# A change to a kernel

A Trainium2 kernel in raw Bass. Each change is traced through the code before it is run; then its result is given, and at the end why.

## The inputs

From the reference program:

~~~python
kernel_name = 'mk_vit_tower_cls_d1_tok_img768_r4_08d37b'
~~~

The reference program's inputs, by name, type and shape:

~~~text
x: float32 [16, 3, 96, 96]
cls_tok: float32 [1, 1, 192]
L0_tok_W: float32 [192, 768]
L0_tok_b: float32 [192]
L0_tok_ln_w: float32 [192]
L0_tok_ln_b: float32 [192]
L0_attn_down_W: float32 [192, 96]
L0_attn_down_b: float32 [96]
L0_attn_up_W: float32 [96, 192]
L0_attn_up_b: float32 [192]
L0_attn_f_in_W: float32 [96, 384]
L0_attn_f_conv_w: float32 [192, 4]
L0_attn_f_conv_b: float32 [192]
L0_attn_f_xproj_W: float32 [192, 56]
L0_attn_f_dt_W: float32 [24, 192]
L0_attn_f_dt_b: float32 [192]
L0_attn_f_A_log: float32 [192, 16]
L0_attn_f_D: float32 [192]
L0_attn_f_out_W: float32 [192, 96]
L0_attn_f_ln_g: float32 [96]
L0_attn_f_ln_b: float32 [96]
L0_attn_b_in_W: float32 [96, 384]
L0_attn_b_conv_w: float32 [192, 4]
L0_attn_b_conv_b: float32 [192]
L0_attn_b_xproj_W: float32 [192, 56]
L0_attn_b_dt_W: float32 [24, 192]
L0_attn_b_dt_b: float32 [192]
L0_attn_b_A_log: float32 [192, 16]
L0_attn_b_D: float32 [192]
L0_attn_b_out_W: float32 [192, 96]
L0_attn_b_ln_g: float32 [96]
L0_attn_b_ln_b: float32 [96]
L0_ffn_Wg: float32 [192, 8]
L0_ffn_W1: float32 [8, 192, 1024]
L0_ffn_W2: float32 [8, 512, 192]
~~~

## The kernel

This version passes the check below. Parts that the changes do not touch are left out, as marked.

~~~python
from contextlib import ExitStack
import numpy as np
import concourse.bass as bass
from concourse import mybir
ALU = mybir.AluOpType
ACT = mybir.ActivationFunctionType
AX = mybir.AxisListType
F32 = mybir.dt.float32
BF16 = mybir.dt.bfloat16
F16 = mybir.dt.float16
U32 = mybir.dt.uint32
P = 128
IMAGES, PATCH, SIDE = 16, 16, 6
SEQ = SIDE * SIDE + 1
N = IMAGES * SEQ
HALF = N // 2
TILES = -(-N // P)
NP_ = TILES * P
D = 192
DK = D // 2
PIX = 3 * PATCH * PATCH
PK = PIX // P
BN = 96
DI = 192
CH = 2 * DI
CC = CH // P
NS, TAPS, R = 16, 4, 24
E, TOP, H = 8, 2, 512
CAP = int(1.2 * N / E)
HC = H // P
KSLOTS = E * CAP
# ... lines 32 to 38 stand in the diff
CPAR = C_A + NS
R_TB, R_LW, R_UB, R_G = 0, D, 2 * D, 3 * D
RPAR = R_G + 2 * BN
W_DOWN, W_XS, W_Z, W_UP, W_G = 0, 2 * BN, 2 * BN + CH, 2 * BN + 2 * CH, 2 * BN + 2 * CH + D
W96 = W_G + 2 * E
K_PATCH, K_REAL, K_REV, K_BASE = 0, TILES, 2 * TILES, 2 * TILES + E
KCON = K_BASE + E
XB, XC, XDT = 0, 2 * NS, 4 * NS
XROWS = XDT + 2 * R
def vit_mamba_moe(nc, a):
    with ExitStack() as ctx:
        def sb(name, shape, dt=F32):
            return ctx.enter_context(nc.sbuf_tensor(name, shape, dt))
        def sem(name):
            return ctx.enter_context(nc.semaphore(name))
        xT = sb("xT", [P, PK, NP_])
        tokW = sb("tokW", [P, PK, D])
        chanp = sb("chanp", [P, CC, CPAR])
# ... lines 57 to 62 stand in the diff
        dtw = sb("dtw", [P, CH])
        outw = sb("outw", [P, CC, BN])
        sel = sb("sel", [3 * 2 * NS, SEL, P], BF16)
        ident = sb("ident", [P, P])
        tri = sb("tri", [P, P], BF16)
        ones = sb("ones", [P, P], BF16)
        iota = sb("iota", [P, KSLOTS], F16)
        w1s = [sb(f"w1_{i}", [DK, 2, 2 * H]) for i in range(2)]
        w2s = [sb(f"w2_{i}", [P, HC, D]) for i in range(2)]
        stats = sb("stats", [P, TILES, 2, 6])
        mv = sb("mv", [P, TILES, 2, 2])
        lnv = sb("lnv", [P, TILES, 2])
        rst = sb("rst", [P, TILES, 2])
        nt = sb("nt", [P, TILES, 2])
        h0 = sb("h0", [P, TILES, D])
        zn = sb("zn", [P, TILES, D])
        znT = sb("znT", [DK, 2 * NP_])
        hF = sb("hF", [BN, N])
        hR = sb("hR", [BN, N])
        halfw = sb("halfw", [P, CC, TAPS + 1])
# ... lines 83 to 88 stand in the diff
        ab, ex, lg = xs, th, xc
        xdt = sb("xdt", [P, N])
        bcr = sb("bcr", [4 * NS, N])
        bparts = sb("bparts", [6 * NS, N], BF16)
        cparts = sb("cparts", [6 * NS, N], BF16)
# ... lines 94 to 103 stand in the diff
        bsum = sb("bsum", [BN, 1])
        xfT = znT
        xhi = sb("xhi", [P, TILES, D], F16)
        xlo = sb("xlo", [P, TILES, D], F16)
        xr = sb("xr", [P, TILES, D])
# ... lines 109 to 118 left out
        wts = sb("wts", [P, TOP, TILES])
        psel = sb("psel", [P, TILES, TOP, E])
        pos = sb("pos", [P, TILES, TOP])
        eb = sb("eb", [P, TILES, TOP])
        over = sb("over", [P, TILES, TOP])
# ... lines 124 to 130 stand in the diff
        thg = [dA[i][:, 0:4 * CAP].rearrange("p (q s) -> p q s", q=2) for i in range(2)]
        gt = [dBu[i][:, 0:4 * CAP].rearrange("p (q s) -> p q s", q=2) for i in range(2)]
        act_t = [sb(f"act{i}", [P, HC, 2 * CAP]) for i in range(2)]
        ye = [sb(f"ye{i}", [CAP, TOP, D]) for i in range(2)]
        zrow = sb("zrow", [1, D])
        ybuf = nc.dram_tensor("ybuf", (SLOTS + 1, D), F32, kind="Internal").ap()
        ps = ctx.enter_context(nc.psum_tensor("ps", [P, 8, 512], F32))
        def halves(b):
            return ps[:, b:b + 2, 0:HALF]
        def split(ap):
            return ap.rearrange("p (s c) -> p s c", s=2)
        def img(ap, lo, hi):
            return ap.rearrange("p (i t) -> p i t", t=SEQ)[:, :, lo:hi]
# ... lines 144 to 153 left out
        s_y = sem("embedding_in_psum")
# ... lines 155 to 169 left out
        s_xc = sem("conv_done")
        s_th = sem("tanh_done")
        s_u = sem("u_ready")
        s_zp = sem("z_in_psum")
        s_zth = sem("z_tanh_done")
        s_sz = sem("silu_z_ready")
        s_xp = sem("xproj_in_psum")
        s_xdt = sem("dt_rows_copied")
        s_hi = sem("high_parts")
        s_r1 = sem("first_rests")
        s_mid = sem("middle_parts")
        s_lo = sem("low_parts")
# ... lines 182 to 198 stand in the diff
        s_gate = sem("y_gated")
        s_gr = sem("y_reversed")
        s_o = sem("mixer_out_in_psum")
        s_yn = sem("mixer_normed")
        s_yt = sem("y_transposed")
# ... lines 204 to 220 left out
        s_w = [sem(f"expert_weights{i}") for i in range(2)]
        s_hp = [sem(f"hidden_in_psum{i}") for i in range(2)]
        s_ht = [sem(f"gate_tanh{i}") for i in range(2)]
        s_hg = [sem(f"gate_product{i}") for i in range(2)]
        s_act = [sem(f"hidden_ready{i}") for i in range(2)]
        s_ye = [sem(f"expert_out_in_psum{i}") for i in range(2)]
        s_yec = [sem(f"expert_out_copied{i}") for i in range(2)]
# ... lines 228 to 239 stand in the diff
            sp.dma_start(ident[:], a["ident"]).then_inc(s_id, 16)
            sp.dma_start(xpw[:], a["xpw"]).then_inc(s_xpw, 16)
            sp.dma_start(sel[:], a["sel"]).then_inc(s_sel, 16)
            sp.dma_start(outw[:], a["outw"]).then_inc(s_late, 16)
            sp.dma_start(tri[:], a["tri"]).then_inc(s_route, 16)
            sp.dma_start(ones[:], a["ones"]).then_inc(s_route, 16)
            sp.dma_start(iota[:], a["iota"]).then_inc(s_route, 16)
            for i in range(2):
                sp.dma_start(w1s[i][:], a["W1"][i]).then_inc(s_w[i], 16)
                sp.dma_start(w2s[i][:], a["W2"][i]).then_inc(s_w[i], 16)
            sp.wait_ge(s_zr, 1)
            sp.dma_start(ybuf[SLOTS:SLOTS + 1, :], zrow[:]).then_inc(s_zs, 16)
# ... lines 252 to 254 left out
            with sp.Fori(0, E // 2 - 1) as j:
                for i in range(2):
# ... lines 257 to 260 left out
                    sp.dma_start(w2s[i][:], a["W2"][bass.ds(2 * j + (2 + i), 1)].rearrange("o p k h -> (o p) k h")).then_inc(s_w[i], 16)
            for i in range(2):
                sp.wait_ge(s_yec[i], E // 2 + 1)
                sp.dma_start(yv[E - 2 + i], ye[i][:]).then_inc(s_yst[i], 16)
            for t in range(TILES):
                rows = min(P, N - t * P)
                sp.wait_ge(s_out, t + 1)
                sp.dma_start(a["out"][t * P:t * P + rows, :], back[0:rows, t, 0, :]).then_inc(s_fin, 16)
            sp.wait_ge(s_fin, 16 * TILES)
        @block.gpsimd
        def _(pool):
            nc.gpsimd.memset(dA[0][:], 0.0).then_inc(s_zero, 1)
# ... lines 273 to 288 stand in the diff
                pool.wait_ge(s_yst[i], 16 * (E // 2 + 1))
            for t in range(TILES):
                for k in range(TOP):
# ... lines 292 to 298 stand in the diff
            def link(ins):
                chain[0] += 1
                ins.then_inc(s_a, 1)
                act.wait_ge(s_a, chain[0])
            def log_rstd(n, cols):
                act.wait_ge(s_var, n)
                link(nc.scalar.activation(lnv[:, :, 0:cols], mv[:, :, 0:cols, 1], ACT.Ln))
                nc.scalar.activation(rst[:, :, 0:cols], lnv[:, :, 0:cols], ACT.Exp, scale=-0.5).then_inc(s_rs, 1)
            for k in range(PK):
                act.dma_start(tokW[:, k, :], a["tokW"][:, k, :]).then_inc(s_px[k], 16)
            act.dma_start(rowp[:], a["rowp"].broadcast_to([P, RPAR])).then_inc(s_par, 16)
# ... lines 310 to 319 left out
            nc.scalar.activation(znT[:, 512:1024], ps[0:DK, 6, :], ACT.Copy).then_inc(s_ztc, 1)
            nc.scalar.activation(znT[:, 1024:1280], ps[0:DK, 7, 0:256], ACT.Copy).then_inc(s_ztc, 1)
            act.wait_ge(s_hf, 1)
            nc.scalar.activation(hR[:], hF[:, ::-1], ACT.Copy).then_inc(s_hr, 1)
            act.wait_ge(s_hw, 1)
            for c in range(CC):
                act.wait_ge(s_xs, c + 1)
                link(nc.scalar.activation(split(xs[:, c, :]), halves(2 * c + 2), ACT.Copy))
# ... lines 328 to 371 stand in the diff
            nc.scalar.activation(yT[:, 512:640], ps[0:BN, 4, 0:128], ACT.Identity, bias=bsum[:, 0:1]).then_inc(s_ytc, 1)
            log_rstd(4, 1)
            act.preload_act_table_set("exp_and_others")
            act.wait_ge(s_xt, 3)
            nc.scalar.activation(xfT[:, 512:1024], ps[0:DK, 6, :], ACT.Copy).then_inc(s_xtc, 1)
            nc.scalar.activation(xfT[:, 1024:1280], ps[0:DK, 7, 0:256], ACT.Copy).then_inc(s_xtc, 1)
            nc.scalar.activation(xhi[:], zn[:], ACT.Copy, scale=SPLIT).then_inc(s_xh, 1)
            act.wait_ge(s_m, 1)
            nc.scalar.activation(em[:], dm[:], ACT.Exp).then_inc(s_em, 1)
            act.wait_ge(s_xrr, 1)
            nc.scalar.activation(xlo[:], xr[:], ACT.Copy).then_inc(s_xl, 1)
            for q in range(4):
                act.wait_ge(s_g, 2 * q + 1)
                cols = slice(q * SLOTS // 4, (q + 1) * SLOTS // 4)
                nc.scalar.activation(xgT[:, 0, cols], ps[0:DK, 4 + 2 * (q % 2), 0:SLOTS // 4], ACT.Copy,
# ... lines 387 to 403 stand in the diff
            V = nc.vector
            def link(ins):
                chain[0] += 1
                ins.then_inc(s_v, 1)
                dve.wait_ge(s_v, chain[0])
            def step(ins):
                chain[0] += 1
                ins.then_inc(s_v, 1)
            def settle():
                dve.wait_ge(s_v, chain[0])
            def moments(n, cols, src):
                for t in range(TILES):
                    for d in range(cols):
                        step(V.bn_stats(stats[:, t, d, :], src(t, d)))
                settle()
                for t in range(TILES):
                    for d in range(cols):
                        step(V.bn_aggr(mv[:, t, d, :], stats[:, t, d, :]))
                settle()
                V.tensor_scalar(mv[:, :, 0:cols, 1], mv[:, :, 0:cols, 1], EPS, None, ALU.add).then_inc(s_var, 1)
            def newton(n, cols):
                r, w, v = rst[:, :, 0:cols], nt[:, :, 0:cols], mv[:, :, 0:cols, 1]
# ... lines 426 to 445 stand in the diff
            newton(2, 1)
            for t in range(TILES):
                V.tensor_scalar(zn[:, t, :], h0[:, t, :], mv[:, t, 0, 0:1], rst[:, t, 0:1],
                                ALU.subtract, ALU.mult).then_inc(s_zn, 1)
            dve.wait_ge(s_zn, TILES)
# ... lines 451 to 454 left out
            V.tensor_scalar(halfw[:], chanp[:, :, 0:TAPS + 1], 0.5, None, ALU.mult).then_inc(s_hw, 1)
# ... lines 456 to 460 left out
            for c in range(CC):
                dve.wait_ge(s_xc0, c + 1)
                for k in range(1, TAPS):
                    o = img(xc[:, c, :], k, SEQ)
                    ins = V.scalar_tensor_tensor(o, img(xs[:, c, :], 0, SEQ - k), halfw[:, c, TAPS - 1 - k:TAPS - k], o,
                                                 ALU.mult, ALU.add)
                    if k < TAPS - 1:
                        link(ins)
                    else:
                        ins.then_inc(s_xc, 1)
# ... lines 471 to 521 stand in the diff
            newton(3, 2)
            for t in range(TILES):
                for d in range(2):
                    step(V.tensor_scalar(yn[:, t, d * BN:(d + 1) * BN], o_of(t, d), mv[:, t, d, 0:1], rst[:, t, d:d + 1],
                                         ALU.subtract, ALU.mult))
            settle()
            link(V.tensor_tensor(yn[:], yn[:], rowp[:, None, R_G:R_G + 2 * BN].broadcast_to([P, TILES, 2 * BN]), ALU.mult))
            V.tensor_tensor(yn[:, :, 0:BN], yn[:, :, 0:BN], yn[:, :, BN:2 * BN], ALU.add).then_inc(s_yn, 1)
# ... lines 530 to 546 left out
            for k in range(TOP):
                src = (lgt, lg2)[k]
# ... lines 549 to 582 left out
            for q in range(4):
                dve.wait_ge(s_g, 2 * q + 2)
                cols = slice(q * SLOTS // 4, (q + 1) * SLOTS // 4)
                V.tensor_scalar(xgT[:, 1, cols], ps[0:DK, 5 + 2 * (q % 2), 0:SLOTS // 4], 1.0 / SPLIT, None,
                                ALU.mult).then_inc(s_gc[1], 1)
            for i in range(2):
                dve.sem_inc(s_hg[i], 1)
                dve.sem_inc(s_act[i], 1)
            with dve.Fori(0, E // 2) as j:
                for i in range(2):
                    for s in range(2):
                        dve.wait_ge(s_ht[s], j * 2 + i + 1)
                        V.scalar_tensor_tensor(gt[s][:], thg[s][:], 1.0, ps[:, 2 * s:2 * s + 2, 2 * CAP:4 * CAP],
                                               ALU.add, ALU.mult).then_inc(s_hg[s], 1)
                        dve.wait_ge(s_hg[s], j * 2 + i + 2)
# ... lines 598 to 617 stand in the diff
                for q in range(2 * TILES):
                    k, t = divmod(q, TILES)
                    pe.wait_ge(ready, t + 1 if k == 0 else TILES)
                    last = nc.tensor.transpose(ps[0:DK, 5 + q // 4, (q % 4) * P:(q % 4 + 1) * P],
                                               zn[:, t, k * DK:(k + 1) * DK], ident[:])
                    if q % 4 == 3 or q == 2 * TILES - 1:
                        last.then_inc(done, 1)
# ... lines 625 to 628 left out
            for h in range(2):
                for k in range(2):
                    last = mm(ps[0:BN, h, 0:HALF], w96[:, W_DOWN + k * BN:W_DOWN + (k + 1) * BN],
# ... lines 632 to 634 left out
            def in_proj(col, bank, c, done):
                for lo, hi, src in parts[c]:
                    for h in range(2):
                        last = mm(ps[lo:hi, bank + h, 0:HALF], w96[:, col + c * P + lo:col + c * P + hi],
# ... lines 639 to 651 left out
            for c in range(CC):
                pe.wait_ge(s_u, c + 1)
                for h in range(2):
                    last = mm(ps[0:XROWS, 6 + h, 0:HALF], xpw[:, c, :], u[:, c, h * HALF:(h + 1) * HALF],
                              start=c == 0, stop=c == CC - 1)
            last.then_inc(s_xp, 1)
# ... lines 658 to 664 stand in the diff
                last.then_inc(s_dtp, 1)
            def bcast(bank, parts, idx, done):
                for h in range(2):
                    last = mm(ps[:, bank + h, 0:HALF], sel[:, idx, :].rearrange("p o m -> p (o m)"),
# ... lines 669 to 709 stand in the diff
                mm(of, g[:, 0, rows], outw[:, 0, :], start=True, stop=False)
                mm(of, g[0:64, 1, rows], outw[0:64, 1, :], start=False, stop=True)
                mm(ob, gR[:, 1, rows], outw[:, 2, :], start=True, stop=False)
                mm(ob, gR[64:P, 0, rows], outw[64:P, 1, :], start=False, stop=True).then_inc(s_o, 1)
            pe.wait_ge(s_yn, 1)
            for t in range(TILES):
                nc.tensor.transpose(ps[0:BN, 3 + t // 4, (t % 4) * P:(t % 4 + 1) * P], yn[:, t, 0:BN],
                                    ident[:]).then_inc(s_yt, 1)
# ... lines 718 to 723 left out
            for t in range(TILES):
                for k in range(2):
                    last = mm(ps[:, 4, t * E:(t + 1) * E], xfT[:, k * NP_ + t * P:k * NP_ + (t + 1) * P],
# ... lines 727 to 730 left out
            for t in range(TILES):
                for b in range(t + 1):
                    last = mm(ps[:, 5, t * TOP * E:(t + 1) * TOP * E], tri[:] if b == t else ones[:],
# ... lines 734 to 736 left out
            for q in range(4):
# ... lines 738 to 740 left out
                for k in range(2):
# ... lines 742 to 744 left out
                    for t in range(TILES):
                        for part in (xhi, xlo):
                            last = mm(ps[0:DK, 4 + 2 * (q % 2) + k, 0:SLOTS // 4], part[:, t, k * DK:(k + 1) * DK],
                                      disp[:, t, q * SLOTS // 4:(q + 1) * SLOTS // 4], start=n == 0, stop=n == 2 * TILES - 1)
                            n += 1
                    last.then_inc(s_g, 1)
            for k in range(2):
# ... lines 752 to 779 stand in the diff
    from concourse.bass_utils import run_bass_kernel_spmd
    I = {k: np.asarray(v) for k, v in inputs.items()}
    f32 = np.float32
    def both(name):
        v = np.concatenate([I["L0_attn_f_" + name], I["L0_attn_b_" + name]], axis=0)
        return v.reshape((CC, P) + v.shape[1:]).swapaxes(0, 1)
    x = I["x"].reshape(IMAGES, 3, SIDE, PATCH, SIDE, PATCH).transpose(1, 3, 5, 0, 2, 4).reshape(PIX, IMAGES, SEQ - 1)
    xT = np.zeros((PIX, NP_), f32)
# ... lines 788 to 790 left out
    base[:N].reshape(IMAGES, SEQ, D)[:, 0] = I["cls_tok"].reshape(D)
    chanp = np.concatenate([both("conv_w"), both("conv_b")[..., None], both("dt_b")[..., None], both("D")[..., None],
                            both("A_log")], axis=2)
    rowp = np.concatenate([I["L0_tok_b"], I["L0_tok_ln_w"], I["L0_attn_up_b"], I["L0_attn_f_ln_g"],
                           I["L0_attn_b_ln_g"]])[None]
# ... lines 796 to 801 stand in the diff
    xpw = np.zeros((CH, XROWS), f32)
    dtw = np.zeros((2 * R, CH), f32)
    sel = np.zeros((3, 2, NS, SEL, P), ml_dtypes.bfloat16)
    for d, w in enumerate("fb"):
        xw = I[f"L0_attn_{w}_xproj_W"]
# ... lines 807 to 816 left out
    kcon = np.concatenate([((tok < N) & (tok % SEQ > 0)), tok < N, np.tile(E - np.arange(E), (P, 1)),
                           np.tile(CAP * np.arange(E), (P, 1))], axis=1).astype(f32)
    at = np.arange(P)
    arrays = {
# ... lines 821 to 827 stand in the diff
        "ident": np.eye(P, dtype=f32),
        "tri": (at[:, None] <= at[None, :]).astype(ml_dtypes.bfloat16),
        "ones": np.ones((P, P), ml_dtypes.bfloat16),
        "iota": np.tile(np.arange(KSLOTS), (P, 1)).astype(np.float16),
# ... lines 832 to 842 left out
~~~

## The check

Each version is built for the chip and then run in the instruction-level simulator with its race detector on. The run must end, and the outputs must be finite and agree with the reference within bounds. A version can fail by a data race, a semaphore race, a deadlock, NaN or inf, wrong values, a read of memory that it has not written, or a refusal by the build. The simulator fills memory that was never written with NaN and refuses most reads of bytes that still belong to an earlier tile.

## Change 1, to the kernel above

~~~diff
--- before.py
+++ after.py
@@ -32,7 +32,7 @@
 SLOTS = TOP * KSLOTS
 EPS = 1e-5
 SPLIT = 1024.0
-PAIRS = NS // 2
+QUADS = NS // 4
 SEL = CC * NS
 DROP = 4096.0
 C_W, C_B, C_DTB, C_D, C_A = 0, TAPS, TAPS + 1, TAPS + 2, TAPS + 3
@@ -57,6 +57,7 @@
         rowp = sb("rowp", [P, RPAR])
         base = sb("base", [P, TILES, D])
         kcon = sb("kcon", [P, KCON])
+        brow = sb("brow", [1, NP_ + D])
         col96 = sb("col96", [BN, 3])
         w96 = sb("w96", [BN, W96])
         xpw = sb("xpw", [P, CC, XROWS])
@@ -83,6 +84,8 @@
         xs = sb("xs", [P, CC, N])
         xc = sb("xc", [P, CC, N])
         th = sb("th", [P, CC, N])
+        pix = xT[:].rearrange("p k n -> p (k n)")
+        zs = pix[:, 0:CC * N].rearrange("p (c n) -> p c n", c=CC)
         sz = sb("sz", [P, CC, N])
         mix = sb("mix", [P, 4, CC, N])
         u, uD, dt, du = (mix[:, i] for i in range(4))
@@ -94,10 +97,11 @@
         negA = sb("negA", [P, CC * NS])
         dA = [sb(f"dA{i}", [P, N]) for i in range(2)]
         Bs = [sb(f"Bs{i}", [P, N]) for i in range(2)]
-        dBu = [sb(f"dBu{i}", [P, N]) for i in range(2)]
+        dBu = [sb(f"dBu{i}", [P, N])[:] for i in range(2)] + [pix[:, (CC + i) * N:(CC + i + 1) * N] for i in range(2)]
         hs = [sb(f"hs{i}", [P, N]) for i in range(2)]
         hc = [sb(f"hc{i}", [P, N]) for i in range(2)]
-        g = sb("g", [P, CC, NP_])
+        g = sb("g", [P, 2, NP_])
+        ysb = xc[:, 0, :]
         gR = xs[:].rearrange("p c n -> p (c n)")[:, 0:2 * NP_].rearrange("p (c n) -> p c n", c=2)
         yn = zn
         yT = sb("yT", [BN, NP_])
@@ -124,7 +128,7 @@
         slot = sb("slot", [P, TILES, TOP])
         row = sb("row", [P, TILES, TOP])
         rowu = sb("rowu", [P, TILES, TOP], U32)
-        disp = xT[:].rearrange("p k n -> p (k n)").bitcast(BF16)[:, 0:TILES * SLOTS].rearrange("p (t s) -> p t s", t=TILES)
+        disp = pix.bitcast(BF16)[:, 0:TILES * SLOTS].rearrange("p (t s) -> p t s", t=TILES)
         flat = mix[:].rearrange("p a c n -> p (a c n)")
         xgT = flat[0:DK, 0:2 * SLOTS].rearrange("p (k s) -> p k s", k=2)
         back = flat[:, 2 * CC * N:2 * CC * N + TILES * TOP * D].rearrange("p (t k d) -> p t k d", t=TILES, k=TOP)
@@ -182,17 +186,24 @@
         s_dtp = sem("dt_in_psum")
         s_ab = sem("abs_done")
         s_lg = sem("log_done")
-        s_mxz = sem("relu_done")
+        s_relu = sem("relu_done")
+        s_dt = sem("dt_ready")
+        s_midc = sem("middle_part_of_C")
+        s_loc = sem("low_part_of_C")
         s_du = sem("du_ready")
         s_aexp = sem("A_exponential")
         s_nA = sem("negA_ready")
         s_zero = sem("borders_zeroed")
         s_uD = sem("uD_ready")
+        s_zs = sem("z_copied")
+        s_szh = sem("z_times_tanh")
+        s_ysb = sem("y_copied")
+        s_brow = sem("bias_row_loaded")
         s_B = [sem(f"B_in_psum{i}") for i in range(2)]
         s_C = [sem(f"C_in_psum{i}") for i in range(2)]
         s_Bs = [sem(f"B_copied{i}") for i in range(2)]
         s_dA = [sem(f"dA_ready{i}") for i in range(2)]
-        s_dbu = [sem(f"dBu_ready{i}") for i in range(2)]
+        s_dbu = [sem(f"dBu_ready{i}") for i in range(4)]
         s_scan = [sem(f"scan_done{i}") for i in range(2)]
         s_hc = [sem(f"hC_ready{i}") for i in range(2)]
         s_acc = [sem(f"hC_summed{i}") for i in range(2)]
@@ -228,12 +239,13 @@
         s_yst = [sem(f"expert_out_stored{i}") for i in range(2)]
         s_zs = sem("zero_row_stored")
         s_zr = sem("zero_row_ready")
-        s_back = sem("rows_gathered")
+        s_back = [sem(f"rows_gathered{t}") for t in range(TILES)]
         s_out = sem("result_ready")
         s_fin = sem("result_stored")
         block = ctx.enter_context(nc.Block())
         @block.sync
         def _(sp):
+            sp.dma_start(brow[:], a["brow"]).then_inc(s_brow, 16)
             for k in range(PK):
                 sp.dma_start(xT[:, k, :], a["xT"][:, k, :]).then_inc(s_px[k], 16)
             sp.dma_start(base[:], a["base"]).then_inc(s_par, 16)
@@ -273,16 +285,43 @@
             nc.gpsimd.memset(dA[1][:], 0.0).then_inc(s_zero, 1)
             nc.gpsimd.memset(g[:, :, N:], 0.0).then_inc(s_zero, 1)
             nc.gpsimd.memset(zrow[:], 0.0).then_inc(s_zr, 1)
-            for i in range(2):
+            for c in range(CC):
+                pool.wait_ge(s_u, c + 1)
+                nc.gpsimd.tensor_scalar(uD[:, c, :], u[:, c, :], chanp[:, c, C_D:C_D + 1], None, ALU.mult).then_inc(s_uD, 1)
+            pool.wait_ge(s_r1, 2)
+            pool.wait_ge(s_uD, CC)
+            nc.gpsimd.tensor_copy(cparts[2 * NS:4 * NS, :], bcr[XC:XDT, :]).then_inc(s_midc, 1)
+            pool.wait_ge(s_midc, 1)
+            nc.gpsimd.tensor_tensor(cparts[4 * NS:6 * NS, :], bcr[XC:XDT, :], cparts[2 * NS:4 * NS, :], ALU.subtract).then_inc(s_loc, 1)
+            pool.wait_ge(s_loc, 1)
+            for c in range(CC):
+                pool.wait_ge(s_zth, c + 1)
+                nc.gpsimd.tensor_tensor(sz[:, c, :], sz[:, c, :], zs[:, c, :], ALU.mult).then_inc(s_szh, 1)
+                pool.wait_ge(s_szh, c + 1)
+                nc.gpsimd.tensor_tensor(sz[:, c, :], sz[:, c, :], zs[:, c, :], ALU.add).then_inc(s_sz, 1)
+            def pool_quad(c, q):
+                for i in range(4):
+                    pool.wait_ge(s_Bs[i % 2], q * 2 + (c * 8 + i // 2 + 1))
+                    nc.gpsimd.tensor_tensor(dBu[i], du[:, c, :], Bs[i % 2][:], ALU.mult).then_inc(s_dbu[i], 1)
+            for i in range(4):
                 pool.sem_inc(s_dbu[i], 1)
-            pool.wait_ge(s_du, CC)
-            nc.gpsimd.memset(gR[:, :, N:], 0.0).then_inc(s_zero, 1)
-            for c in range(CC):
-                with pool.Fori(0, PAIRS) as p:
-                    for i in range(2):
-                        pool.wait_ge(s_Bs[i], c * PAIRS + p + 1)
-                        pool.wait_ge(s_scan[i], p + (c * PAIRS + 1))
-                        nc.gpsimd.tensor_tensor(dBu[i][:], du[:, c, :], Bs[i][:], ALU.mult).then_inc(s_dbu[i], 1)
+            for c in range(CC):
+                pool.wait_ge(s_du, c + 1)
+                if c == 0:
+                    with pool.Fori(0, QUADS) as q:
+                        pool_quad(c, q)
+                    pool.wait_ge(s_lg, CC)
+                    nc.gpsimd.memset(gR[:, :, N:], 0.0).then_inc(s_zero, 1)
+                else:
+                    with pool.Fori(0, QUADS - 1) as q:
+                        pool_quad(c, q)
+                    pool.wait_ge(s_ysb, c)
+                    if c == 1:
+                        nc.gpsimd.tensor_tensor(g[:, 0, 0:N], ysb, sz[:, 0, :], ALU.mult).then_inc(s_gate, 1)
+                    else:
+                        nc.gpsimd.tensor_tensor(g[:, 1, 0:N], ysb, sz[:, 1, :], ALU.mult).then_inc(s_gate, 1)
+                        nc.gpsimd.tensor_tensor(gR[:, 0, 0:N][:, ::-1], ysb, sz[:, 1, :], ALU.mult).then_inc(s_gate, 1)
+                    pool_quad(c, QUADS - 1)
             pool.wait_ge(s_row, 1)
             pool.wait_ge(s_zs, 16)
             for i in range(2):
@@ -292,7 +331,7 @@
                     pool.indirect_dma_start(
                         out=back[:, t, k, :], out_offset=None, in_=ybuf,
                         in_offset=bass.IndirectOffsetOnAxis(ap=rowu[:, t, k:k + 1], axis=0)
-                    ).then_inc(s_back, 16)
+                    ).then_inc(s_back[t], 16)
         @block.scalar
         def _(act):
             chain = [0]
@@ -328,44 +367,57 @@
                 nc.scalar.activation(xc[:, c, :], xs[:, c, :], ACT.Identity, bias=halfw[:, c, TAPS:TAPS + 1],
                                      scale=halfw[:, c, TAPS - 1:TAPS]).then_inc(s_xc0, 1)
             for c in range(CC):
-                act.wait_ge(s_zp, c + 1)
-                nc.scalar.activation(split(sz[:, c, :]), halves(2 * c), ACT.Tanh, scale=0.5).then_inc(s_zth, 1)
                 act.wait_ge(s_xc, c + 1)
                 nc.scalar.activation(th[:, c, :], xc[:, c, :], ACT.Tanh).then_inc(s_th, 1)
+                act.wait_ge(s_zp, c + 1)
+                nc.scalar.activation(split(sz[:, c, :]), halves(2 * c), ACT.Tanh, scale=0.5)
+                nc.scalar.activation(split(zs[:, c, :]), halves(2 * c), ACT.Copy).then_inc(s_zth, 1)
             act.preload_act_table_set("natural_log_exp_and_others")
             nc.scalar.activation(negA[:].rearrange("p (c n) -> p c n", c=CC), chanp[:, :, C_A:C_A + NS], ACT.Exp).then_inc(s_aexp, 1)
             act.wait_ge(s_xp, 1)
             nc.scalar.activation(split(xdt[XDT:XROWS, :]), ps[XDT:XROWS, 6:8, 0:HALF], ACT.Copy).then_inc(s_xdt, 1)
             nc.scalar.activation(split(bparts[2 * NS:4 * NS, :]), ps[XB:XC, 6:8, 0:HALF], ACT.Copy).then_inc(s_hi, 1)
             nc.scalar.activation(split(cparts[0:2 * NS, :]), ps[XC:XDT, 6:8, 0:HALF], ACT.Copy).then_inc(s_hi, 1)
-            act.wait_ge(s_r1, 1)
-            nc.scalar.activation(bparts[0:2 * NS, :], bcr[XB:XC, :], ACT.Copy).then_inc(s_mid, 1)
-            act.wait_ge(s_r1, 2)
-            nc.scalar.activation(cparts[2 * NS:4 * NS, :], bcr[XC:XDT, :], ACT.Copy).then_inc(s_mid, 1)
             for c in range(CC):
                 act.wait_ge(s_dtp, c + 1)
-                link(nc.scalar.activation(split(ab[:, c, :]), halves(2 * c), ACT.Abs, bias=chanp[:, c, C_DTB:C_DTB + 1]))
-                s_ab_here = nc.scalar.activation(ex[:, c, :], ab[:, c, :], ACT.Exp, scale=-1.0)
-                s_ab_here.then_inc(s_ab, 1)
+                nc.scalar.activation(split(ab[:, c, :]), halves(2 * c), ACT.Abs, bias=chanp[:, c, C_DTB:C_DTB + 1]).then_inc(s_ab, 1)
+                if c == 0:
+                    act.wait_ge(s_r1, 1)
+                    nc.scalar.activation(bparts[0:2 * NS, :], bcr[XB:XC, :], ACT.Copy).then_inc(s_mid, 1)
+            for c in range(CC):
                 act.wait_ge(s_ab, c + 1)
+                link(nc.scalar.activation(ex[:, c, :], ab[:, c, :], ACT.Exp, scale=-1.0))
                 nc.scalar.activation(lg[:, c, :], ex[:, c, :], ACT.Ln, bias=1.0).then_inc(s_lg, 1)
             act.wait_ge(s_zero, 3)
             act.wait_ge(s_nA, 1)
-            act.wait_ge(s_du, CC)
-            with act.Fori(0, CC) as c:
-                with act.Fori(0, PAIRS) as p:
-                    for i in range(2):
-                        act.wait_ge(s_scan[i], c * PAIRS + p + 1)
-                        dtc = dt[:, bass.ds(c, 1), :].rearrange("p o n -> p (o n)")
-                        nc.scalar.activation(img(dA[i][:], 1, SEQ), img(dtc, 1, SEQ), ACT.Exp,
-                                             scale=negA[:, bass.ds(c * NS + p * 2 + i, 1)]).then_inc(s_dA[i], 1)
-                        act.wait_ge(s_B[i], c * PAIRS + p + 1)
-                        act.wait_ge(s_dbu[i], c * PAIRS + p + 1)
-                        nc.scalar.activation(split(Bs[i][:]), halves(2), ACT.Copy).then_inc(s_Bs[i], 1)
-            for c in range(1, CC):
-                lo = 64 if c == 1 else 0
-                act.wait_ge(s_gate, c + 1)
-                nc.scalar.activation(gR[lo:P, c - 1, 0:N], g[lo:P, c, N - 1::-1], ACT.Copy).then_inc(s_gr, 1)
+            def copy_b(slot, uses):
+                act.wait_ge(s_B[slot], uses)
+                nc.scalar.activation(split(Bs[slot][:]), halves(2), ACT.Copy).then_inc(s_Bs[slot], 1)
+            def act_quad(c, q, copies, mid=None):
+                for i in range(4):
+                    act.wait_ge(s_scan[i % 2], q * 2 + (c * 8 + i // 2 + 1))
+                    nc.scalar.activation(img(dA[i % 2][:], 1, SEQ), img(dt[:, c, :], 1, SEQ), ACT.Exp,
+                                         scale=negA[:, bass.ds(q * 4 + (c * NS + i), 1)]).then_inc(s_dA[i % 2], 1)
+                    if i < copies:
+                        act.wait_ge(s_dbu[i], q + (c * QUADS + 2))
+                        copy_b(i % 2, q * 2 + (c * 8 + i // 2 + 2))
+                    if i == 1 and mid:
+                        mid()
+            def copy_y(c):
+                for i in range(2):
+                    act.wait_ge(s_acc[i], 8 * (c + 1) + 1)
+                if c > 0:
+                    act.wait_ge(s_gate, c)
+                nc.scalar.activation(split(ysb), halves(0), ACT.Copy, scale=0.5).then_inc(s_ysb, 1)
+            copy_b(0, 1)
+            copy_b(1, 1)
+            for c in range(CC):
+                act.wait_ge(s_dt, c + 1)
+                if c > 0:
+                    act_quad(c, 0, 4, lambda: copy_y(c - 1))
+                with act.Fori(min(c, 1), QUADS - (c == CC - 1)) as q:
+                    act_quad(c, q, 4)
+            act_quad(CC - 1, QUADS - 1, 2)
             log_rstd(3, 2)
             act.wait_ge(s_yt, TILES)
             nc.scalar.activation(yT[:, 0:512], ps[0:BN, 3, :], ACT.Identity, bias=bsum[:, 0:1]).then_inc(s_ytc, 1)
@@ -387,17 +439,26 @@
                                      scale=1.0 / SPLIT).then_inc(s_gc[0], 1)
             for i in range(2):
                 act.sem_inc(s_yec[i], 1)
-            with act.Fori(0, E // 2) as j:
-                for i in range(2):
-                    for s in range(2):
-                        act.wait_ge(s_hp[s], j * 2 + i + 1)
-                        act.wait_ge(s_hg[s], j * 2 + i + 1)
-                        nc.scalar.activation(thg[s][:], ps[:, 2 * s:2 * s + 2, 2 * CAP:4 * CAP], ACT.Tanh,
-                                             scale=0.5).then_inc(s_ht[s], 1)
-                    act.wait_ge(s_ye[i], j + 2)
-                    act.wait_ge(s_yst[i], j * 16 + 16)
-                    nc.scalar.activation(ye[i][:], ps[0:CAP, 4 + i, 0:TOP * D].rearrange("p (k d) -> p k d", k=TOP),
-                                         ACT.Copy).then_inc(s_yec[i], 1)
+            def gate_tanh(j, i):
+                for s in range(2):
+                    act.wait_ge(s_hp[s], j * 2 + (i + 1))
+                    act.wait_ge(s_hg[s], j * 2 + (i + 1))
+                    nc.scalar.activation(thg[s][:], ps[:, 2 * s:2 * s + 2, 2 * CAP:4 * CAP], ACT.Tanh,
+                                         scale=0.5).then_inc(s_ht[s], 1)
+            def copy_out(j, i):
+                act.wait_ge(s_ye[i], j + 2)
+                act.wait_ge(s_yst[i], j * 16 + 16)
+                nc.scalar.activation(ye[i][:], ps[0:CAP, 4 + i, 0:TOP * D].rearrange("p (k d) -> p k d", k=TOP),
+                                     ACT.Copy).then_inc(s_yec[i], 1)
+            gate_tanh(0, 0)
+            with act.Fori(0, E // 2 - 1) as j:
+                gate_tanh(j, 1)
+                copy_out(j, 0)
+                gate_tanh(j + 1, 0)
+                copy_out(j, 1)
+            gate_tanh(E // 2 - 1, 1)
+            copy_out(E // 2 - 1, 0)
+            copy_out(E // 2 - 1, 1)
         @block.vector
         def _(dve):
             chain = [0]
@@ -426,20 +487,15 @@
                 dve.wait_ge(s_var, n)
                 dve.wait_ge(s_rs, n)
                 link(V.tensor_tensor(w, r, r, ALU.mult))
-                link(V.tensor_tensor(w, w, v, ALU.mult))
-                link(V.tensor_scalar(w, w, -0.5, 1.5, ALU.mult, ALU.add))
-                link(V.tensor_tensor(r, r, w, ALU.mult))
+                link(V.scalar_tensor_tensor(w, w, -0.5, v, ALU.mult, ALU.mult))
+                link(V.scalar_tensor_tensor(r, w, 1.5, r, ALU.add, ALU.mult))
+            dve.wait_ge(s_y, TILES)
+            moments(1, 1, lambda t, d: ps[:, t, 0:D])
+            newton(1, 1)
+            for t in range(TILES):
+                step(V.tensor_scalar(h0[:, t, :], ps[:, t, 0:D], mv[:, t, 0, 0:1], rst[:, t, 0:1], ALU.subtract, ALU.mult))
+            settle()
             dve.wait_ge(s_par, 48)
-            for t in range(TILES):
-                dve.wait_ge(s_y, t + 1)
-                step(V.tensor_tensor(h0[:, t, :], ps[:, t, 0:D], rowp[:, R_TB:R_TB + D], ALU.add))
-            settle()
-            moments(1, 1, lambda t, d: h0[:, t, :])
-            newton(1, 1)
-            link(V.tensor_tensor(rst[:, :, 0], rst[:, :, 0], kcon[:, K_PATCH:K_PATCH + TILES], ALU.mult))
-            for t in range(TILES):
-                step(V.tensor_scalar(h0[:, t, :], h0[:, t, :], mv[:, t, 0, 0:1], rst[:, t, 0:1], ALU.subtract, ALU.mult))
-            settle()
             link(V.tensor_tensor(h0[:], h0[:], rowp[:, None, R_LW:R_LW + D].broadcast_to([P, TILES, D]), ALU.mult))
             link(V.tensor_tensor(h0[:], h0[:], base[:], ALU.add))
             moments(2, 1, lambda t, d: h0[:, t, :])
@@ -471,51 +527,50 @@
             for c in range(CC):
                 dve.wait_ge(s_th, c + 1)
                 V.scalar_tensor_tensor(u[:, c, :], th[:, c, :], 1.0, xc[:, c, :], ALU.add, ALU.mult).then_inc(s_u, 1)
-            for c in range(CC):
-                dve.wait_ge(s_zth, c + 1)
-                V.scalar_tensor_tensor(split(sz[:, c, :]), split(sz[:, c, :]), 1.0, halves(2 * c), ALU.add,
-                                       ALU.mult).then_inc(s_sz, 1)
             dve.wait_ge(s_hi, 1)
             V.tensor_tensor(split(bcr[XB:XC, :]), ps[XB:XC, 6:8, 0:HALF], split(bparts[2 * NS:4 * NS, :]), ALU.subtract).then_inc(s_r1, 1)
             dve.wait_ge(s_hi, 2)
             V.tensor_tensor(split(bcr[XC:XDT, :]), ps[XC:XDT, 6:8, 0:HALF], split(cparts[0:2 * NS, :]), ALU.subtract).then_inc(s_r1, 1)
-            dve.wait_ge(s_mid, 1)
-            V.tensor_tensor(bparts[4 * NS:6 * NS, :], bcr[XB:XC, :], bparts[0:2 * NS, :], ALU.subtract).then_inc(s_lo, 1)
-            dve.wait_ge(s_mid, 2)
-            V.tensor_tensor(cparts[4 * NS:6 * NS, :], bcr[XC:XDT, :], cparts[2 * NS:4 * NS, :], ALU.subtract).then_inc(s_lo, 1)
             dve.wait_ge(s_aexp, 1)
             V.tensor_scalar(negA[:], negA[:], -1.0, None, ALU.mult).then_inc(s_nA, 1)
             for c in range(CC):
-                dve.wait_ge(s_u, c + 1)
-                V.tensor_scalar(uD[:, c, :], u[:, c, :], chanp[:, c, C_D:C_D + 1], None, ALU.mult).then_inc(s_uD, 1)
                 dve.wait_ge(s_ab, c + 1)
-                link(V.tensor_scalar(split(dt[:, c, :]), halves(2 * c), chanp[:, c, C_DTB:C_DTB + 1], 0.0, ALU.add, ALU.max))
+                V.tensor_scalar(split(dt[:, c, :]), halves(2 * c), chanp[:, c, C_DTB:C_DTB + 1], 0.0, ALU.add, ALU.max).then_inc(s_relu, 1)
+                if c == 0:
+                    dve.wait_ge(s_mid, 1)
+                    V.tensor_tensor(bparts[4 * NS:6 * NS, :], bcr[XB:XC, :], bparts[0:2 * NS, :], ALU.subtract).then_inc(s_lo, 1)
+            for c in range(CC):
+                dve.wait_ge(s_relu, c + 1)
                 dve.wait_ge(s_lg, c + 1)
-                link(V.tensor_tensor(dt[:, c, :], dt[:, c, :], lg[:, c, :], ALU.add))
+                V.tensor_tensor(dt[:, c, :], dt[:, c, :], lg[:, c, :], ALU.add).then_inc(s_dt, 1)
+                dve.wait_ge(s_dt, c + 1)
                 V.tensor_tensor(du[:, c, :], dt[:, c, :], u[:, c, :], ALU.mult).then_inc(s_du, 1)
-            dve.wait_ge(s_sz, CC)
             dve.wait_ge(s_zero, 3)
             for i in range(2):
                 dve.sem_inc(s_scan[i], 1)
                 dve.sem_inc(s_hc[i], 1)
-            with dve.Fori(0, CC) as c:
-                with dve.Fori(0, PAIRS) as p:
+            def dve_quad(c, q):
+                for pair in range(2):
+                    uses = q * 2 + (c * 8 + pair)
                     for i in range(2):
-                        dve.wait_ge(s_dA[i], c * PAIRS + p + 1)
-                        dve.wait_ge(s_dbu[i], c * PAIRS + p + 2)
-                        dve.wait_ge(s_hc[i], c * PAIRS + p + 1)
-                        V.tensor_tensor_scan(hs[i][:], dA[i][:], dBu[i][:], 0.0, ALU.mult, ALU.add).then_inc(s_scan[i], 1)
+                        dve.wait_ge(s_dA[i], uses + 1)
+                        dve.wait_ge(s_dbu[2 * pair + i], q + (c * QUADS + 2))
+                        dve.wait_ge(s_hc[i], uses + 1)
+                        V.tensor_tensor_scan(hs[i][:], dA[i][:], dBu[2 * pair + i], 0.0, ALU.mult, ALU.add).then_inc(s_scan[i], 1)
                     for i in range(2):
-                        dve.wait_ge(s_C[i], c * PAIRS + p + 1)
-                        dve.wait_ge(s_acc[i], c * PAIRS + p + 1)
-                        dve.wait_ge(s_scan[i], c * PAIRS + p + 2)
+                        dve.wait_ge(s_C[i], uses + 1)
+                        dve.wait_ge(s_acc[i], uses + 1)
+                        dve.wait_ge(s_scan[i], uses + 2)
                         V.tensor_tensor(split(hc[i][:]), split(hs[i][:]), halves(4 + 2 * i), ALU.mult).then_inc(s_hc[i], 1)
-                for i in range(2):
-                    dve.wait_ge(s_acc[i], (c + 1) * PAIRS + 1)
-                V.scalar_tensor_tensor(
-                    g[:, bass.ds(c, 1), 0:N].rearrange("p o (s n) -> p (o s) n", s=2),
-                    halves(0), 0.5, sz[:, bass.ds(c, 1), :].rearrange("p o (s n) -> p (o s) n", s=2),
-                    ALU.mult, ALU.mult).then_inc(s_gate, 1)
+            for c in range(CC):
+                with dve.Fori(0, QUADS) as q:
+                    dve_quad(c, q)
+            dve.wait_ge(s_sz, CC)
+            dve.wait_ge(s_zero, 4)
+            for i in range(2):
+                dve.wait_ge(s_acc[i], 8 * CC + 1)
+            V.scalar_tensor_tensor(split(gR[:, 1, 0:N][:, ::-1]), halves(0), 0.5, split(sz[:, 2, :]),
+                                   ALU.mult, ALU.mult).then_inc(s_gr, 1)
             dve.wait_ge(s_o, TILES)
             o_of = lambda t, d: ps[:, d, t * BN:(t + 1) * BN]
             moments(3, 2, o_of)
@@ -598,20 +653,21 @@
                         dve.wait_ge(s_ye[i], j + 1)
                         V.scalar_tensor_tensor(act_t[i][:, 2 * s:2 * s + 2, :], gt[s][:], 0.5,
                                                ps[:, 2 * s:2 * s + 2, 0:2 * CAP], ALU.mult, ALU.mult).then_inc(s_act[s], 1)
-            dve.wait_ge(s_back, 16 * TILES * TOP)
-            for t in range(TILES):
-                step(V.scalar_tensor_tensor(h0[:, t, :], back[:, t, 0, :], wts[:, 0, t:t + 1], h0[:, t, :], ALU.mult, ALU.add))
-            settle()
-            for t in range(TILES):
+            for t in range(TILES):
+                dve.wait_ge(s_back[t], 16 * TOP)
+                link(V.scalar_tensor_tensor(h0[:, t, :], back[:, t, 0, :], wts[:, 0, t:t + 1], h0[:, t, :], ALU.mult, ALU.add))
                 V.scalar_tensor_tensor(back[:, t, 0, :], back[:, t, 1, :], wts[:, 1, t:t + 1], h0[:, t, :],
                                        ALU.mult, ALU.add).then_inc(s_out, 1)
         @block.tensor
         def _(pe):
             mm = nc.tensor.matmul
+            pe.wait_ge(s_brow, 16)
+            for t in range(TILES):
+                mm(ps[:, t, 0:D], brow[:, t * P:(t + 1) * P], brow[:, NP_:NP_ + D], start=True, stop=False)
             for k in range(PK):
                 pe.wait_ge(s_px[k], 32)
                 for t in range(TILES):
-                    last = mm(ps[:, t, 0:D], xT[:, k, t * P:(t + 1) * P], tokW[:, k, :], start=k == 0, stop=k == PK - 1)
+                    last = mm(ps[:, t, 0:D], xT[:, k, t * P:(t + 1) * P], tokW[:, k, :], start=False, stop=k == PK - 1)
                     if k == PK - 1:
                         last.then_inc(s_y, 1)
             def transpose_rows(ready, done):
@@ -658,7 +714,7 @@
             pe.wait_ge(s_dtw, 16)
             pe.wait_ge(s_xdt, 1)
             for c in range(CC):
-                pe.wait_ge(s_sz, c + 1)
+                pe.wait_ge(s_zth, c + 1)
                 for h in range(2):
                     last = mm(ps[:, 2 * c + h, 0:HALF], dtw[XDT:XROWS, c * P:(c + 1) * P],
                               xdt[XDT:XROWS, h * HALF:(h + 1) * HALF], start=True, stop=True)
@@ -669,41 +725,44 @@
                               parts[:, h * HALF:(h + 1) * HALF], start=True, stop=True)
                 last.then_inc(done, 1)
             pe.wait_ge(s_sel, 16)
-            pe.wait_ge(s_lo, 2)
-            pe.wait_ge(s_du, 2)
+            pe.wait_ge(s_lo, 1)
+            pe.wait_ge(s_relu, 2)
             bcast(2, bparts, slice(0, 1), s_B[0])
-            pe.wait_ge(s_du, CC)
-            bcast(4, cparts, slice(0, 1), s_C[0])
-            pe.wait_ge(s_Bs[0], 1)
-            bcast(2, bparts, slice(1, 2), s_B[1])
-            bcast(6, cparts, slice(1, 2), s_C[1])
+            pe.wait_ge(s_relu, CC)
+            pe.wait_ge(s_loc, 1)
+            for k in range(1, 4):
+                pe.wait_ge(s_Bs[(k - 1) % 2], (k - 1) // 2 + 1)
+                bcast(2, bparts, slice(k, k + 1), s_B[k % 2])
+                if k < 3:
+                    bcast(2 + 2 * k, cparts, slice(k - 1, k), s_C[k - 1])
             pe.wait_ge(s_uD, CC)
             for i in range(2):
                 pe.sem_inc(s_acc[i], 1)
-            def add_state(i, pairs_done):
-                pe.wait_ge(s_hc[i], pairs_done + 1)
-                for h in range(2):
-                    last = mm(ps[:, h, 0:HALF], ident[:], hc[i][:, h * HALF:(h + 1) * HALF],
-                              start=False, stop=False, skip_group_check=True)
-                last.then_inc(s_acc[i], 1)
+            def pe_quad(c, q, ahead=4):
+                for i in range(4):
+                    pe.wait_ge(s_hc[i % 2], q * 2 + (c * 8 + i // 2 + 2))
+                    for h in range(2):
+                        last = mm(ps[:, h, 0:HALF], ident[:], hc[i % 2][:, h * HALF:(h + 1) * HALF],
+                                  start=False, stop=False, skip_group_check=True)
+                    last.then_inc(s_acc[i % 2], 1)
+                    if i < 2 + ahead // 2:
+                        bcast(4 + 2 * (i % 2), cparts, bass.ds(q * 4 + (c * NS + i + 2), 1), s_C[i % 2])
+                    if ahead:
+                        pe.wait_ge(s_Bs[(i + 1) % 2], q * 2 + (c * 8 + (i + 3) // 2 + 1))
+                        bcast(2, bparts, bass.ds(q * 4 + (c * NS + i + 4), 1), s_B[i % 2])
             for c in range(CC):
                 if c > 0:
-                    pe.wait_ge(s_gate, c)
+                    pe.wait_ge(s_ysb, c)
                 for h in range(2):
                     mm(ps[:, h, 0:HALF], ident[:], uD[:, c, h * HALF:(h + 1) * HALF],
                        start=True, stop=False, skip_group_check=True)
-                done = c * PAIRS
-                with pe.Fori(0, PAIRS if c < CC - 1 else PAIRS - 1) as p:
-                    for i in range(2):
-                        pe.wait_ge(s_Bs[1 - i], p + (done + 1 + i))
-                        bcast(2, bparts, bass.ds(p * 2 + (c * NS + 2 + i), 1), s_B[i])
-                        add_state(i, p + (done + 1))
-                        bcast(4 + 2 * i, cparts, bass.ds(p * 2 + (c * NS + 2 + i), 1), s_C[i])
-            for i in range(2):
-                add_state(i, CC * PAIRS)
+                with pe.Fori(0, QUADS - (c == CC - 1)) as q:
+                    pe_quad(c, q)
+            pe_quad(CC - 1, QUADS - 1, ahead=0)
             pe.wait_ge(s_late, 16)
-            pe.wait_ge(s_gr, 2)
+            pe.wait_ge(s_gate, 3)
             pe.wait_ge(s_zero, 4)
+            pe.wait_ge(s_gr, 1)
             for t in range(TILES):
                 rows = slice(t * P, (t + 1) * P)
                 of, ob = (ps[:, d, t * BN:(t + 1) * BN] for d in range(2))
@@ -752,28 +811,37 @@
                 pe.wait_ge(s_gc[k], 4)
             for i in range(2):
                 pe.sem_inc(s_ye[i], 1)
-            with pe.Fori(0, E // 2) as j:
-                for i in range(2):
-                    pe.wait_ge(s_w[i], j * 32 + 32)
-                    for s in range(2):
-                        pe.wait_ge(s_act[s], j * 2 + i + 1)
-                        for q in range(2 * s, 2 * s + 2):
-                            for half in range(2):
-                                for k in range(2):
-                                    src = xgT[:, k, :].rearrange("p (k e c) -> p e k c", k=TOP, e=E)[:, bass.ds(2 * j + i, 1)]
-                                    col = half * H + q * P
-                                    last = mm(ps[:, q, half * 2 * CAP:(half + 1) * 2 * CAP].rearrange("p (k c) -> p k c", k=TOP),
-                                              w1s[i][:, k, col:col + P], src.rearrange("p o k c -> p (o k) c"),
-                                              start=k == 0, stop=k == 1)
-                        last.then_inc(s_hp[s], 1)
-                    pe.wait_ge(s_yec[i], j + 1)
-                    for s in range(2):
-                        pe.wait_ge(s_act[s], j * 2 + i + 2)
-                    for k in range(TOP):
-                        for q in range(HC):
-                            last = mm(ps[0:CAP, 4 + i, k * D:(k + 1) * D], act_t[i][:, q, k * CAP:(k + 1) * CAP],
-                                      w2s[i][:, q, :], start=q == 0, stop=q == HC - 1)
-                    last.then_inc(s_ye[i], 1)
+            def up(j, i):
+                pe.wait_ge(s_w[i], j * 32 + 32)
+                for s in range(2):
+                    pe.wait_ge(s_act[s], j * 2 + (i + 1))
+                    for q in range(2 * s, 2 * s + 2):
+                        for half in range(2):
+                            for k in range(2):
+                                src = xgT[:, k, :].rearrange("p (k e c) -> p e k c", k=TOP, e=E)[:, bass.ds(j * 2 + i, 1)]
+                                col = half * H + q * P
+                                last = mm(ps[:, q, half * 2 * CAP:(half + 1) * 2 * CAP].rearrange("p (k c) -> p k c", k=TOP),
+                                          w1s[i][:, k, col:col + P], src.rearrange("p o k c -> p (o k) c"),
+                                          start=k == 0, stop=k == 1)
+                    last.then_inc(s_hp[s], 1)
+            def down(j, i):
+                pe.wait_ge(s_yec[i], j + 1)
+                for s in range(2):
+                    pe.wait_ge(s_act[s], j * 2 + (i + 2))
+                for k in range(TOP):
+                    for q in range(HC):
+                        last = mm(ps[0:CAP, 4 + i, k * D:(k + 1) * D], act_t[i][:, q, k * CAP:(k + 1) * CAP],
+                                  w2s[i][:, q, :], start=q == 0, stop=q == HC - 1)
+                last.then_inc(s_ye[i], 1)
+            up(0, 0)
+            with pe.Fori(0, E // 2 - 1) as j:
+                up(j, 1)
+                down(j, 0)
+                up(j + 1, 0)
+                down(j, 1)
+            up(E // 2 - 1, 1)
+            down(E // 2 - 1, 0)
+            down(E // 2 - 1, 1)
 def kernel(**inputs):
     import concourse.bacc as bacc
     import ml_dtypes
@@ -796,6 +864,7 @@
     col96 = np.stack([I["L0_attn_down_b"], I["L0_attn_f_ln_b"], I["L0_attn_b_ln_b"]], axis=1)
     def rows96(w):
         return w.reshape(2, DK, -1).transpose(1, 0, 2).reshape(DK, -1)
+    brow = np.concatenate([((np.arange(NP_) < N) & (np.arange(NP_) % SEQ > 0)).astype(f32), I["L0_tok_b"]])[None]
     fi, bi = I["L0_attn_f_in_W"], I["L0_attn_b_in_W"]
     w96 = np.concatenate([rows96(I["L0_attn_down_W"]), fi[:, :DI], bi[:, :DI], fi[:, DI:], bi[:, DI:],
                           I["L0_attn_up_W"], rows96(I["L0_ffn_Wg"])], axis=1)
@@ -821,7 +890,7 @@
         "xT": xT.reshape(PK, P, NP_).transpose(1, 0, 2),
         "tokW": I["L0_tok_W"].T.reshape(PK, P, D).transpose(1, 0, 2),
         "base": base.reshape(TILES, P, D).transpose(1, 0, 2),
-        "chanp": chanp, "rowp": rowp, "col96": col96, "w96": w96, "kcon": kcon,
+        "chanp": chanp, "rowp": rowp, "col96": col96, "w96": w96, "kcon": kcon, "brow": brow,
         "xpw": xpw.reshape(CC, P, XROWS).transpose(1, 0, 2), "dtw": dtw,
         "outw": both("out_W"),
         "sel": sel.reshape(6 * NS, SEL, P),
~~~

### Trace

1. Hunks in order.
- Constants: `PAIRS` becomes `QUADS = 4`. With N=592, NP_=640, HALF=296, CC=3, NS=16, CAP=88.
- SBUF: adds `brow` [1,832]; `pix` is a flat view of `xT` (3840 columns). `zs` takes columns 0:1776 and `dBu[2]`, `dBu[3]` take 1776:2960. `g` shrinks to two chunks; `ysb = xc[:, 0, :]`.
- Semaphores: `s_dt`, `s_midc`, `s_loc`, `s_szh`, `s_ysb`, `s_brow`, four `s_dbu`, one `s_back` per tile; `s_zs` is bound a second time.
- Pool: uD, the C parts, silu(z), dBu in quads, gating, reversed `gR`.
- ACT: z copy, split Abs/Exp loops, quads, y copy, reordered experts.
- DVE: statistics from PSUM, shorter Newton step, quads, final `gR[:, 1]`, per-tile combine.
- PE: bias as a K=1 matmul, new bank schedule, `up`/`down` pipeline.
- Host: `brow` array.

2. Does the double `s_zs` break a wait? The later `s_zs = sem("zero_row_stored")` replaces the name before any engine block is written. The z path signals on `s_zth` and `s_szh`, so the first semaphore is simply unused. The SP store and Pool's `wait_ge(s_zs, 16)` share the later one.

3. Space: `brow` adds 3328 B and `g` loses 2560 B, a growth of 768 B. The visible large tensors come to about 206.5 KB against about 212,800 B; the left-out small ones ([P,5,8] is 160 B each) cannot be totalled exactly, but the growth is small.

4. Embedding. `brow` is 1 on real patch tokens and 0 elsewhere, so K=1 products add tok_b with `start=True`, one bank per t. The xT products use `start=False` and add, as the Trainium skill's PSUM page describes for set written-bits. Class and padding columns yield zero if xT is zero there: `xT = np.zeros(...)`, with the fill line left out. Zero mean and variance EPS give (0-0)*rst = 0, matching the removed K_PATCH mask. DVE waits `s_y, TILES`, so no bank is still being written. Newton: w=r², w=-0.5·w·v, r=(w+1.5)r; the same formula. rowp and base are first read after `s_par, 48`.

5. z path. ACT writes Tanh into sz and Copy into zs; only the Copy increments `s_zth`. Could Pool or PE proceed with Tanh unfinished? The ScalarE queue is strict FIFO per the Trainium skill's PSUM page, and the Copy is the later instruction on it, so its completion is taken to cover the Tanh. PE then overwrites banks 2c and 2c+1 after `s_zth`. Pool computes z·tanh, waits `s_szh`, adds z. The old contents of xT were consumed by the embedding long before.

6. C parts. Pool waits `s_r1, 2`; DVE incremented that after `s_hi, 2`. It writes cparts[32:64], waits `s_midc`, then subtracts into cparts[64:96]. All operands are SBUF and both inputs start at 32. PE waits `s_loc`, which also covers the reads of banks 6 and 7 by DVE and, through `s_hi`, by ACT.

7. dt. Abs increments `s_ab` c+1; DVE relu reads the same banks after it. Exp waits `s_ab`, Ln follows `link`, and DVE adds after `s_relu` and `s_lg`, then waits `s_dt` before du. The middle waits run DVE r1 → ACT `s_mid` → DVE `s_lo`; ACT has needed only `s_r1, 1`, already issued, so there is no cycle.

8. First B trips. PE writes B0 into banks 2,3 after `s_relu, 2`, frees them through Bs[0]≥1 for B1, Bs[1]≥1 for B2, Bs[0]≥2 for B3. C0 goes to banks 4,5 and C1 to 6,7. ACT's first two copies fill Bs. At c=0,q=0,i=0 it waits scan[0]≥1 (base), writes dA[0], waits dbu[0]≥2, copies B2. At i=1 it copies B3. PE i=0 waits hc[0]≥2, adds, writes C2, waits Bs[1]≥2 (B3 copied), writes B4. ACT i=2 waits scan[0]≥2 and dbu[2]≥2, then s_B[0]≥3, which is B4. DVE pair 1 needs dA[1]≥2 from ACT i=3, reachable. No cycle.

9. Pool no longer waits `s_scan`. Is dBu overwritten under a scan? For q=1, dBu[0] waits Bs[0]≥3. ACT produces that in q=0,i=2 after scan[0]≥2, which is the scan that read dBu[0]. dBu[2] waits Bs[0]≥4, produced in q=1,i=0 after scan[0]≥3, the scan of dBu[2]. Slots 1 and 3 match through scan[1]. The missing wait is supplied by that chain.

10. Border c=0→1. PE q=3: i=2 writes B18, i=3 adds so acc[1]=9, writes C17, waits Bs[0]≥10. ACT at c=1,q=0,i=0 waits scan[0]≥9 and dbu[0]≥6, copies B18: 10. PE writes B19 and waits `s_ysb, 1`. ACT i=1 copies B19, then `copy_y(0)` sees acc≥9 on both slots. PE restarts banks 0,1. Pool for dbu[0]≥6 needs only du, lg and Bs. It closes.

11. Gates. Pool takes y0 after three quads of c=1; ACT's `copy_y(1)` in c=2 waits gate≥1 before overwriting ysb. Pool takes y1 later, writing g[:,1] and gR[:,0]. `ysb` aliases lg chunk 0, last read by DVE before `s_dt` 2, which ACT waited. Pool reads sz that it wrote earlier without waiting `s_sz`: later dBu increments were consumed by ACT, whose Bs and ysb signals Pool awaited, so the older write is ordered.

12. Last quad. c=2,q=3: ACT copies i=0,1 as uses 24 (B46, B47). PE with `ahead=0` writes C46, C47 only. Sel index peaks at 47. acc reaches 1+24=25, equal to DVE's `8 * CC + 1`.

13. `gR` aliases xs/ab. Pool's border memset waits `s_lg, CC`, after every ab read. DVE writes chunk 1 reversed after `s_zero, 4`; PE waits gate 3, zero 4, gr 1, so banks 0,1 are read before being reused. Reversed outputs are unit steps of -1 along the free dimension; partition dim is untouched. The 0.5 factor appears once on each path.

14. Experts. PE `up(0,0)`, then up(j,1), down(j,0), up(j+1,0), down(j,1). up(j,1) waits act≥2j+2, after DVE has read banks 0–3. DVE at j=1,i=0 needs ye[0]≥2, from down(0,0), issued before up(1,0). up(1,0) waits w[0]≥64; SP's waits for that reload are left out, but copy_out(0,0) precedes gate_tanh(1,0) and depends on down(0,0), not on up(1,0). ACT order matches.

15. Combine: each `s_back[t]` receives two increments of 16 and DVE waits 32; `link` orders h0 before the second product.

16. No fault emerged. The riskiest access is Pool's dBu overwrite without a scan wait, closed by `act.wait_ge(s_scan[i % 2], ...)` ahead of `copy_b`. Residual risk is the tight SBUF and the builder's handling of reversed, split output patterns. The forecast is a pass.

Verdict before the run: it passes the check (chance of passing: 82 in 100).

### Result

The version passed the check.

## Why change 1 passed

A near version failed with a data race:

~~~text
RaceCondition: Single-core race (core 0)
WRITE(xs) without proper synchronization with prior op READ(xs) which is Activation instruction #45, but this WRITE is only synchronized with Activation instructions through #38.
Prior Instruction I-372 : ACT Activation wait:S[abs_done]>=2 out=[dt.float32@th_set+592:[[1776, 128], [1, 592]]] in=[dt.float32@xs_set+592:[[1776, 128], [1, 592]], 0, -1, 0] func=ActivationFunctionType.Exp  update:S[scalar_chain]++1
Current Instruction I-170 :  PL Memset wait:S[conv_done]>=3 out=[dt.float32@xs_set+592:[[1776, 128], [640, 2], [1, 48]]] mode=Const constant=0  update:S[borders_zeroed]++1
~~~

From that version to this one:

~~~diff
--- before.py
+++ after.py
@@ -300,6 +300,4 @@
                 pool.wait_ge(s_szh, c + 1)
                 nc.gpsimd.tensor_tensor(sz[:, c, :], sz[:, c, :], zs[:, c, :], ALU.add).then_inc(s_sz, 1)
-            pool.wait_ge(s_xc, CC)
-            nc.gpsimd.memset(gR[:, :, N:], 0.0).then_inc(s_zero, 1)
             def pool_quad(c, q):
                 for i in range(4):
@@ -313,4 +311,6 @@
                     with pool.Fori(0, QUADS) as q:
                         pool_quad(c, q)
+                    pool.wait_ge(s_lg, CC)
+                    nc.gpsimd.memset(gR[:, :, N:], 0.0).then_inc(s_zero, 1)
                 else:
                     with pool.Fori(0, QUADS - 1) as q:
~~~

The easiest place to break was the border memset of `gR`. `gR` is a view of `xs`, and `ab` is `xs` under another name. The borders are flat columns 592 to 639 and 1232 to 1279. They lie in chunks 1 (592 to 1183) and 2 (1184 to 1775) of `ab`, which Abs writes and Exp reads.

The passing version runs the memset after `pool.wait_ge(s_lg, CC)`. Each Ln that raises `s_lg` follows its Exp through `link`, so at 3 every Exp has finished reading `ab`. The kernel before the change waited `s_du, CC` instead, which follows `s_lg` through DVE.

The near version put the memset before the quads, after `pool.wait_ge(s_xc, CC)`. That wait covers only the convolution. The message names the pair: the Exp waiting `abs_done>=2`, reading `xs_set+592`, and the memset waiting `conv_done>=3`, writing from the same offset, with Pool synchronized only through Activation #38 while the Exp is #45.

The deciding rule is in the message: a write needs synchronization with the earlier read. That the bytes coincide follows from the code. Placing the memset after the c=0 quads cannot stall the scan: `act.wait_ge(s_zero, 3)` needs only the first three memsets, and `s_lg` does not wait on the fourth.

The trace in hindsight. Step 13 decided it: "Pool's border memset waits `s_lg, CC`, after every ab read" is the ordering that the near version lacks. Step 16 ranks the dBu overwrite as riskiest; the chain it cites recounts correctly (Bs[0]≥3 follows scan[0]≥2). Steps 3, 4 and 14 rested partly on left-out lines: the SBUF total, the fill of `xT`, and SP's waits for the weight reloads. Step 5 took the Copy's completion to cover the Tanh. The run settles the SBUF total, the builder's acceptance of the reversed split outputs and the simulator's view of that Tanh; it says nothing of the chip.

To carry over. When a clear of a buffer's borders is moved in a kernel where that buffer is a view of another, map its columns onto every alias and check that the wait before it covers the last reader of those bytes, not just the last reader under the older name.
